# A change to a kernel

A Trainium2 kernel in Tile for eight cores. Each change is traced through the code before it is run; then its result is given, and at the end why.

## The inputs

From the reference program:

~~~python
kernel_name = 'mk_seq_preln_d2_jaxref_r8_d6b3ec'
~~~

The reference program's inputs, by name, type and shape, before any split over the cores:

~~~text
L0_attn_x: bfloat16 [2, 1024, 128]
L0_attn_Wq: bfloat16 [16, 64, 128]
L0_attn_bq: bfloat16 [16, 64]
L0_attn_Wk: bfloat16 [16, 64, 128]
L0_attn_bk: bfloat16 [16, 64]
L0_attn_Wv: bfloat16 [16, 64, 128]
L0_attn_bv: bfloat16 [16, 64]
L0_attn_proj: bfloat16 [1024, 128]
L0_ffn_W: bfloat16 [128, 128]
L0_ffn_Wp: bfloat16 [32, 128]
L0_ffn_bp: bfloat16 [32]
L0_ffn_sim: bfloat16 [32, 4]
L0_ffn_temp: bfloat16 [1]
L0_ffn_Wd0: bfloat16 [1, 128]
L0_ffn_Wu0: bfloat16 [128, 1]
L0_ffn_Wd1: bfloat16 [2, 128]
L0_ffn_Wu1: bfloat16 [128, 2]
L0_ffn_Wd2: bfloat16 [4, 128]
L0_ffn_Wu2: bfloat16 [128, 4]
L0_ffn_Wd3: bfloat16 [8, 128]
L0_ffn_Wu3: bfloat16 [128, 8]
L1_attn_W_k: bfloat16 [128, 128]
L1_attn_W_v: bfloat16 [128, 128]
L1_attn_W_o: bfloat16 [128, 128]
L1_ffn_Wr1: bfloat16 [128, 32]
L1_ffn_br1: bfloat16 [32]
L1_ffn_Wr2: bfloat16 [32, 8]
L1_ffn_br2: bfloat16 [8]
L1_ffn_Ws1: bfloat16 [128, 512]
L1_ffn_bs1: bfloat16 [512]
L1_ffn_Ws2: bfloat16 [512, 128]
L1_ffn_bs2: bfloat16 [128]
L1_ffn_We1: bfloat16 [8, 128, 512]
L1_ffn_be1: bfloat16 [8, 512]
L1_ffn_We2: bfloat16 [8, 512, 128]
L1_ffn_be2: bfloat16 [8, 128]
~~~

## The kernel

This version passes the check below. Parts that the changes do not touch are left out, as marked.

~~~python
import numpy as np
from contextlib import ExitStack
import concourse.bass as bass
from concourse import mybir
from concourse.masks import make_identity
F32 = mybir.dt.float32
BF16 = mybir.dt.bfloat16
F16 = mybir.dt.float16
ACTF = mybir.ActivationFunctionType
ALU = mybir.AluOpType
AX = mybir.AxisListType
EPS = 1e-5
GROUPS = [list(range(8))]
def input_shard_spec():
    heads = ("core_b", "hbm")
    return {
        "L0_attn_x": ("core_a", None, None),
        "L0_attn_Wq": (heads, None, None),
        "L0_attn_Wk": (heads, None, None),
        "L0_attn_Wv": (heads, None, None),
        "L0_attn_bq": (heads, None),
        "L0_attn_bv": (heads, None),
    }
class _Once:
    def __init__(self, pool):
        self.pool, self.tiles = pool, {}
    def tile(self, shape, dt, name):
        if name not in self.tiles:
            self.tiles[name] = self.pool.tile(shape, dt, name=name)
        return self.tiles[name]
def kernel(tc, ins, outs):
    with ExitStack() as ctx:
        _kernel(ctx, tc, ins, outs)
def _kernel(ctx, tc, ins, outs):
    nc = tc.nc
    out = outs[0]
    sb = _Once(ctx.enter_context(tc.tile_pool(name="sb", bufs=1)))
    psS = ctx.enter_context(tc.tile_pool(name="psS", bufs=2, space=bass.MemoryType.PSUM))
    psZ = ctx.enter_context(tc.tile_pool(name="psZ", bufs=1, space=bass.MemoryType.PSUM))
    psM = ctx.enter_context(tc.tile_pool(name="psM", bufs=2, space=bass.MemoryType.PSUM))
    pP = ctx.enter_context(tc.tile_pool(name="pP", bufs=6))
    nc.scalar.preload_act_table_set("natural_log_exp_and_others")
    def after(inst, earlier):
        tc.add_manual_dep(inst.ins, earlier.ins.name,
                          mybir.DependencyInfo(mybir.DependencyClass.NoSync, mybir.DependencyReason.DATA), reason="order")
    def sps(shape, dt=F32):
        return psS.tile(shape, dt, name="s_ps", tag="s")
    def mps(shape, dt=F32):
        return psM.tile(shape, dt, name="m_ps", tag="m")
    x = ins["L0_attn_x"]
    xb = sb.tile([128, 8, 128], BF16, name="xb")
# ... lines 52 to 54 left out
    pj = sb.tile([128, 16, 128], BF16, name="pj")
    wqkv = sb.tile([128, 3, 2, 128], BF16, name="wqkv")
    for i, nme in enumerate(("Wq", "Wk", "Wv")):
        nc.sync.dma_start(out=wqkv[:, i], in_=ins["L0_attn_" + nme][:, :, :].rearrange("(a two) d e -> (two d) a e", two=2))
    bqT = sb.tile([128, 2], BF16, name="bqT")
    with nc.allow_non_contiguous_dma(reason="small"):
        nc.sync.dma_start(out=bqT[:], in_=ins["L0_attn_bq"][:, :].rearrange("(a two) d -> (two d) a", two=2))
    bvT = sb.tile([128, 2], BF16, name="bvT")
# ... lines 63 to 65 left out
    wb1 = sb.tile([128, 128], BF16, name="wb1")
    nc.sync.dma_start(out=wb1[:], in_=ins["L0_ffn_W"][:, :])
    wb2 = sb.tile([64, 128], BF16, name="wb2")
    wu = sb.tile([128, 32], BF16, name="wu")
# ... lines 70 to 72 left out
    ident = sb.tile([128, 128], BF16, name="ident")
    make_identity(nc, ident[:])
    nmask = sb.tile([128, 128], BF16, name="nmask")
# ... lines 76 to 78 left out
    identh = sb.tile([128, 128], F16, name="identh")
    nc.gpsimd.tensor_copy(out=identh[:], in_=ident[:])
    sim = sb.tile([32, 4], BF16, name="sim")
    bp = sb.tile([32, 1], BF16, name="bp")
    temp = sb.tile([32, 1], BF16, name="temp")
    bpb = sb.tile([128, 32], BF16, name="bpb")
# ... lines 85 to 91 left out
        with nc.allow_non_contiguous_dma(reason="small"):
            nc.sync.dma_start(out=wu[:, 8 * g:8 * g + r], in_=ins[f"L0_ffn_Wu{g}"][:, :])
    for r in range(2):
        nc.sync.dma_start(out=pj[64 * r:64 * r + 64], in_=ins["L0_attn_proj"][:, :].rearrange("(j d) e -> d j e", d=64))
    xo = sb.tile([128, 2, 128], BF16, name="xo")
    xov = x[0, bass.ds((pid_sp % 4) * 256, 256), :].rearrange("(h u) d -> h u d", h=4)
    for j in range(2):
        for a in range(2):
            nc.sync.dma_start(out=xo[64 * j + 32 * a:64 * j + 32 * a + 32, :, :],
                              in_=xov[2 * a + j].rearrange("(k u) d -> u k d", k=2))
    wc = sb.tile([128, 3, 128], BF16, name="wc")
    for i, nme in enumerate(("L1_attn_W_k", "L1_attn_W_v", "L1_attn_W_o")):
        nc.sync.dma_start(out=wc[:, i, :], in_=ins[nme][:, :])
    wkc = sb.tile([16, 128], BF16, name="wkc")
    nc.sync.dma_start(out=wkc[:], in_=ins["L1_attn_W_k"][bass.ds(pid_sp * 16, 16), :])
    w1 = sb.tile([128, 9, 512], BF16, name="w1")
    w1b = sb.tile([128, 9, 512], BF16, name="w1b")
    w2 = sb.tile([128, 9, 4, 128], BF16, name="w2")
    nc.sync.dma_start(out=w1[:, 0:8, :], in_=ins["L1_ffn_We1"][:, :, :].rearrange("e c i -> c e i"))
    nc.sync.dma_start(out=w1[:, 8, :], in_=ins["L1_ffn_Ws1"][:, :])
    nc.sync.dma_start(out=w1b[:, 0:8, :], in_=ins["L1_ffn_We1"][:, 127, :].partition_broadcast(128))
    nc.sync.dma_start(out=w1b[:, 8, :], in_=ins["L1_ffn_Ws1"][127, :].partition_broadcast(128))
    wr1 = sb.tile([128, 32], BF16, name="wr1")
    wr1b = sb.tile([128, 32], BF16, name="wr1b")
    nc.sync.dma_start(out=wr1[:], in_=ins["L1_ffn_Wr1"][:, :])
    nc.sync.dma_start(out=wr1b[:], in_=ins["L1_ffn_Wr1"][127, :].partition_broadcast(128))
    wr2 = sb.tile([33, 8], BF16, name="wr2")
    nc.sync.dma_start(out=wr2[0:32, :], in_=ins["L1_ffn_Wr2"][:, :])
    nc.sync.dma_start(out=wr2[32:33, :], in_=ins["L1_ffn_br2"][:].unsqueeze(0))
    b2 = sb.tile([9, 128], BF16, name="b2")
    nc.sync.dma_start(out=b2[0:8, :], in_=ins["L1_ffn_be2"][:, :])
    nc.sync.dma_start(out=b2[8:9, :], in_=ins["L1_ffn_bs2"][:].unsqueeze(0))
    nc.sync.dma_start(out=w2[:, 0:8, :, :], in_=ins["L1_ffn_We2"][:, :, :].rearrange("e (p k) c -> p e k c", k=4))
    nc.sync.dma_start(out=w2[:, 8, :, :], in_=ins["L1_ffn_Ws2"][:, :].rearrange("(p k) c -> p k c", k=4))
    mhalf = sb.tile([128, 1], F32, name="mhalf")
    nc.vector.memset(mhalf[:], -0.5)
    epsc = sb.tile([128, 1], F32, name="epsc")
    nc.vector.memset(epsc[:], EPS)
    V = sb.tile([128, 8, 4, 65], F16, name="V")
    nc.gpsimd.memset(V[:, :, :, 64:65], 1.0)
    bdm = sb.tile([128, 128], BF16, name="bdm")
    nc.gpsimd.memset(bdm[:], 1.0)
    bdv = bdm[:].rearrange("p (b k) -> p b k", k=8)
    nc.gpsimd.affine_select(out=bdv, in_=bdv, pattern=[[-8, 16], [0, 8]], compare_op=ALU.is_ge,
                            fill=0.0, base=0, channel_multiplier=1)
    nc.gpsimd.affine_select(out=bdv, in_=bdv, pattern=[[8, 16], [0, 8]], compare_op=ALU.is_ge,
                            fill=0.0, base=7, channel_multiplier=-1)
    ones32 = sb.tile([32, 32], F32, name="ones32")
    nc.gpsimd.memset(ones32[:], 1.0)
    KA = sb.tile([128, 32, 32], BF16, name="KA")
    QA = sb.tile([128, 32, 32], BF16, name="QA")
    KT = sb.tile([128, 1024], BF16, name="KT")
    QTz = [sb.tile([128, 1024], BF16, name=f"QTz{g}") for g in range(4)]
    nc.gpsimd.memset(KA[:], 0.0)
    nc.gpsimd.memset(KA[:, :, 10:12], 1.0)
    nc.gpsimd.memset(QA[:], 0.0)
    nc.gpsimd.memset(QA[:, :, 8:10], 1.0)
    for g in range(4):
        nc.gpsimd.memset(QTz[g][:], 0.0)
    perm = sb.tile([128, 2, 256], F32, name="perm")
    nc.gpsimd.memset(perm[:], 0.0)
    permv = perm[:].rearrange("p k (a j u) -> p k j a u", a=2, j=2)
    for j in range(2):
        for k in range(2):
            nc.gpsimd.tensor_copy(out=permv[:, k, j, :, 32 * k:32 * k + 32],
                                  in_=ident[:, 64 * j:64 * j + 64].rearrange("p (a u) -> p a u", a=2))
    def rstd_act(rs, var):
        nc.scalar.activation(rs, var, ACTF.Ln, bias=epsc[:])
        return nc.scalar.activation(rs, rs, ACTF.Exp, scale=-0.5)
    rs_exp = [None, None]
    xn = sb.tile([128, 8, 128], F16, name="xn")
    xnT = sb.tile([128, 1024], F16, name="xnT")
    A16 = sb.tile([128, 2, 2, 128], F16, name="A16")
    cb = sb.tile([128, 2, 2], F32, name="cb")
    wvT = sb.tile([128, 256], BF16, name="wvT")
    qT = [sb.tile([128, 1024], F16, name=f"qT{h}") for h in range(4)]
    x1 = [sb.tile([128, 128], F32, name=f"x1_{k}") for k in range(2)]
    zn = [sb.tile([128, 8, 2, 64], F16, name=f"zn{a}") for a in range(2)]
    bvf = sb.tile([128, 2], F32, name="bvf")
    nc.gpsimd.tensor_copy(out=bvf[:], in_=bvT[:])
    zs2 = [sb.tile([128, n], F16, name=f"zs{m}") for m, n in enumerate((1024, 1024))]
    dens = sb.tile([128, 4, 8], F32, name="dens")
    warm = sb.tile([128, 512], BF16, name="warm")
    nc.vector.memset(warm[:], 0.0)
    w_ps = psZ.tile([128, 512], F32, name="w_ps", tag="z1")
    for _ in range(9):
        nc.tensor.matmul(w_ps[:], lhsT=warm[:, 0:128], rhs=warm[:], start=True, stop=True)
    xT0 = [None]
    def a_ln(q):
        st = sb.tile([128, 4, 6], F32, name=f"stA{q}")
        mv = sb.tile([128, 4, 2], F32, name=f"mvA{q}")
        rs = sb.tile([128, 4], F32, name=f"rsA{q}")
        nm = sb.tile([128, 4], F32, name=f"nmA{q}")
        for k in range(4):
            nc.vector.bn_stats(out=st[:, k, :], in_=xb[:, 4 * q + k, :])
        for k in range(4):
            nc.vector.bn_aggr(out=mv[:, k, :], in_=st[:, k, :])
        rs_exp[q] = rstd_act(rs[:], mv[:, :, 1])
        nm_op = nc.vector.scalar_tensor_tensor(out=nm[:], in0=mv[:, :, 0], scalar=-1.0, in1=rs[:], op0=ALU.mult, op1=ALU.mult)
        if q == 1:
            after(nm_op, xT0[0])
        for k in range(4):
            if k != 3:
                norm[q] = nc.vector.tensor_scalar(out=xn[:, 4 * q + k, :], in0=xb[:, 4 * q + k, :], scalar1=rs[:, k:k + 1],
                                        scalar2=nm[:, k:k + 1], op0=ALU.mult, op1=ALU.add)
            else:
                nc.scalar.activation(xn[:, 4 * q + k, :], xb[:, 4 * q + k, :], ACTF.Identity, scale=rs[:, k:k + 1],
                                     bias=nm[:, k:k + 1])
    norm = [None, None]
    def a_transpose(q):
        t_ps = mps([128, 512], F16)
        for k in range(4):
            nc.tensor.transpose(t_ps[:, 128 * k:128 * (k + 1)], xn[:, 4 * q + k, :], identh[:])
        if q == 0:
            xT0[0] = nc.vector.tensor_copy(out=xnT[:, 0:512], in_=t_ps[:])
        else:
            nc.vector.tensor_copy(out=xnT[:, 512:1024], in_=t_ps[:])
    def a_weights():
        a_ps = [sps([128, 256]) for _ in range(2)]
        for j in range(2):
            r = slice(64 * j, 64 * j + 64)
            for a in range(2):
                nc.tensor.matmul(a_ps[j][:, 128 * a:128 * a + 128], lhsT=wqkv[r, 0, a, :], rhs=wqkv[r, 1, a, :],
                                 start=True, stop=True)
            after(nc.scalar.copy(out=A16[:, j].rearrange("p a f -> p (a f)"), in_=a_ps[j][:]), rs_exp[0])
        c_ps = [mps([128, 2]) for _ in range(2)]
        for j in range(2):
            r = slice(64 * j, 64 * j + 64)
            for a in range(2):
                nc.tensor.matmul(c_ps[j][:, a:a + 1], lhsT=wqkv[r, 1, a, :], rhs=bqT[r, a:a + 1], start=True, stop=True)
            nc.scalar.copy(out=cb[:, j], in_=c_ps[j][:])
    def a_wv():
        wv_ps = mps([128, 256], BF16)
        for a in range(2):
            nc.tensor.transpose(wv_ps[:, 128 * a:128 * a + 128], wqkv[:, 2, a, :], ident[:])
        nc.vector.tensor_copy(out=wvT[:], in_=wv_ps[:])
    def make_q(h, o, act):
        q_ps = psZ.tile([128, 512], F32, name="q_ps", tag="z1") if h == 1 and o == 0 else mps([128, 512])
        sl = slice(512 * o, 512 * o + 512)
        nc.tensor.matmul(q_ps[:], lhsT=A16[:, h % 2, h // 2, :], rhs=xnT[:, sl], start=True, stop=True)
        c = cb[:, h % 2, h // 2:h // 2 + 1]
        if act:
            nc.scalar.activation(qT[h][:, sl], q_ps[:], ACTF.Identity, bias=c)
        else:
            nc.vector.tensor_scalar(out=qT[h][:, sl], in0=q_ps[:], scalar1=c, scalar2=None, op0=ALU.add)
    def make_v(k2):
        v_ps = mps([128, 2, 256])
        for o in range(2):
            nc.tensor.matmul(v_ps[:, o, :], lhsT=xnT[:, 256 * k2 + 128 * o:256 * k2 + 128 * o + 128], rhs=wvT[:],
                             start=True, stop=True)
        dst = V[:, 2 * k2:2 * k2 + 2, :, 0:64]
        src = v_ps[:].rearrange("p o (h d) -> p o h d", h=4)
        if k2 % 2 == 0:
            nc.scalar.copy(out=dst, in_=src)
        else:
            nc.vector.tensor_copy(out=dst, in_=src)
    NB = [(0, 4), (4, 4)]
    CH = [(0, slice(0, 128)), (1, slice(0, 128))]
    PIECES = [[[(0, 0, 4, 0), (1, 1, 4, 512), (3, 3, 4, 896)], [(2, 2, 4, 0)]],
# ... lines 251 to 253 left out
    identf = sb.tile([128, 128], F32, name="identf")
    mxs = sb.tile([128, 32], F32, name="mxs")
    nmx = sb.tile([32, 128], F32, name="nmx")
    def row_max():
        nc.vector.tensor_copy(out=identf[:], in_=ident[:])
        for h in range(4):
            for blk in range(8):
                s_ps = sps([128, 1024])
                n = 128 * blk + 128
                for o in range(0, n, 512):
                    w = min(512, n - o)
                    nc.tensor.matmul(s_ps[:, o:o + w], lhsT=qT[h][:, 128 * blk:128 * blk + 128], rhs=xnT[:, o:o + w],
                                     start=True, stop=(o + w < n), skip_group_check=True)
                nc.tensor.matmul(s_ps[:, n - 128:n], lhsT=nmask[:], rhs=ident[:], start=False, stop=True, skip_group_check=True)
                nc.vector.tensor_reduce(out=mxs[:, 8 * h + blk:8 * h + blk + 1], in_=s_ps[:, 0:n], axis=AX.X, op=ALU.max)
        t_ps = mps([32, 128])
        nc.tensor.matmul(t_ps[:], lhsT=mxs[:], rhs=identf[:], start=True, stop=True)
        nc.vector.tensor_scalar(out=nmx[:], in0=t_ps[:], scalar1=-1.0, scalar2=None, op0=ALU.mult)
    def scores(h, pieces):
        s_ps = sps([128, 1024])
        for i, lo, hi, o in pieces:
            nc.tensor.matmul(s_ps[:, o:o + 128 * (hi - lo)], lhsT=xnT[:, 128 * i:128 * i + 128],
                             rhs=qT[h][:, 128 * lo:128 * hi], start=True, stop=(i != lo), skip_group_check=True)
            if i == lo:
                nc.tensor.matmul(s_ps[:, o:o + 128], lhsT=ident[:], rhs=nmask[:], start=False, stop=True, skip_group_check=True)
            if safe[0]:
                for blk in range(lo, hi):
                    row = 8 * h + blk
                    nc.tensor.matmul(s_ps[:, o + 128 * (blk - lo):o + 128 * (blk - lo) + 128],
                                     lhsT=identf[0:32, row:row + 1].to_broadcast([32, 128]), rhs=nmx[:],
                                     start=False, stop=True, skip_group_check=True)
        used = max(o + 128 * (hi - lo) for _, lo, hi, o in pieces)
        p_sb = pP.tile([128, 1024], BF16, name="p_sb", tag="p")
        nc.scalar.activation(p_sb[:, 0:used], s_ps[:, 0:used], ACTF.Exp, scale=0.125)
        return p_sb
    def pv(m, h, part, p_sb, z):
        first = part == 0
        b0 = NB[m][0]
        for i, lo, hi, o in PIECES[m][part]:
            for sblk in range(hi - 1, lo - 1, -1):
                nc.tensor.matmul(z[:, sblk - b0, :], lhsT=p_sb[:, o + 128 * (sblk - lo):o + 128 * (sblk - lo) + 128],
                                 rhs=V[:, i, h, :], start=first, stop=False, skip_group_check=True)
                first = False
    def znorm(m, h, z):
        b0, nb = NB[m]
        d = dens[:, h, b0:b0 + nb]
        nc.vector.tensor_copy(out=d, in_=z[:, 0:nb, 64])
        rd = pP.tile([128, 4], F32, name="rd", tag="rd")
        nc.vector.reciprocal(out=rd[:, 0:nb], in_=d)
        nc.vector.tensor_tensor(out=zn[h // 2][:, b0:b0 + nb, h % 2, :], in0=z[:, 0:nb, 0:64],
                                in1=rd[:, 0:nb].unsqueeze(2).to_broadcast([128, nb, 64]), op=ALU.mult)
    zt_mm = [None, None]
    q_mm, qa_done, qt_mm = [None, None], [None, None], [None, None]
    def ztrans(m, a):
        b0, nb = NB[m]
        t_ps = mps([128, 512], F16)
        for k in range(nb):
            zt_mm[m] = nc.tensor.transpose(t_ps[:, 128 * k:128 * k + 128], zn[a][:, b0 + k].rearrange("p j d -> p (j d)"), identh[:])
        w = 128 * nb
        nc.vector.tensor_scalar(out=zs2[m][:, w * a:w * a + w], in0=t_ps[:, 0:w], scalar1=bvf[:, a:a + 1], scalar2=None, op0=ALU.add)
    def bps(m, shape, dt=F32):
        return mps(shape, dt) if m == 0 else psZ.tile(shape, dt, name="b_ps", tag="z1")
    projected = [False] * 2
    def proj(m):
        k, r = CH[m]
        o_ps = bps(m, [128, 128])
        for j16 in range(16):
            for j in range(2):
                q = slice(64 * j, 64 * j + 64)
                mm = nc.tensor.matmul(o_ps[q, :], lhsT=zs2[m][q, j16::16], rhs=pj[q, j16, :],
                                      start=(j16 == 0), stop=(j16 == 15), tile_position=(64 * j, 64 * j))
                if m == 1 and j16 + j == 0:
                    after(mm, q_mm[0])
            if j16 % 4 == 3 and j16 < 15:
                yield
        st = nc.vector.scalar_tensor_tensor(out=x1[k][:], in0=o_ps[:], scalar=0.125, in1=xo[:, k, :],
# ... lines 330 to 333 left out
    RB = 196
    rhsB = sb.tile([128, RB], F16, name="rhsB")
    biasB = sb.tile([128, 36], F32, name="biasB")
    wuT = sb.tile([32, 128], BF16, name="wuT")
    wcT = sb.tile([128, 3, 128], BF16, name="wcT")
    G = sb.tile([128, 128], BF16, name="G")
    wkcT = sb.tile([128, 16], BF16, name="wkcT")
    def prep_weights():
        simf = sb.tile([32, 4], F32, name="simf")
        sq = sb.tile([32, 4], F32, name="simsq")
# ... lines 344 to 347 left out
        nrm = sb.tile([32, 4], F32, name="nrm")
        nc.vector.tensor_scalar(out=nrm[:], in0=n_ps[:], scalar1=1e-24, scalar2=None, op0=ALU.max)
        nc.scalar.activation(nrm[:], nrm[:], ACTF.Ln)
        nc.scalar.activation(nrm[:], nrm[:], ACTF.Exp, scale=-0.5)
        sc = sb.tile([32, 1], F32, name="sc")
        nc.gpsimd.tensor_scalar(out=sc[:], in0=temp[:], scalar1=float(np.log(1.0 / 0.01)), scalar2=None, op0=ALU.min)
        nc.scalar.activation(sc[:], sc[:], ACTF.Exp)
        bp128 = sb.tile([32, 128], BF16, name="bp128")
        nc.gpsimd.tensor_copy(out=bp128[:], in_=bp[:].to_broadcast([32, 128]))
        simn = sb.tile([32, 4], F16, name="simn")
# ... lines 358 to 370 left out
        yield
        s_ps = mps([128, 8])
        nc.tensor.matmul(s_ps[:, 0:4], lhsT=wb2[0:32, :], rhs=simn[:], start=True, stop=True)
        nc.tensor.matmul(s_ps[:, 4:8], lhsT=bp128[:], rhs=simn[:], start=True, stop=True)
        nc.vector.tensor_copy(out=rhsB[:, 160:164], in_=s_ps[:, 0:4])
        nc.vector.tensor_copy(out=biasB[:, 32:36], in_=s_ps[:, 4:8])
        nc.gpsimd.tensor_copy(out=biasB[:, 0:32], in_=bpb[:])
        yield
    def prep_c():
# ... lines 380 to 388 left out
        mg = sb.tile([128, 128], BF16, name="mg")
# ... lines 390 to 395 left out
    def prep_ffn():
        subs = [nc.gpsimd.tensor_tensor(out=wr1[:], in0=wr1[:], in1=wr1b[:], op=ALU.subtract)]
        nc.sync.dma_start(out=wr1[127:128, :], in_=ins["L1_ffn_br1"][:].unsqueeze(0))
        for e in range(9):
            subs.append(nc.gpsimd.tensor_tensor(out=w1[:, e, :], in0=w1[:, e, :], in1=w1b[:, e, :], op=ALU.subtract))
        for sub in subs:
            tc.add_manual_dep(sub.ins, qa_copy[0].ins.name,
                              mybir.DependencyInfo(mybir.DependencyClass.NoSync, mybir.DependencyReason.DATA), reason="late")
        nc.sync.dma_start(out=w1[127:128, 0:8, :], in_=ins["L1_ffn_be1"][:, :].unsqueeze(0))
        nc.sync.dma_start(out=w1[127:128, 8, :], in_=ins["L1_ffn_bs1"][:].unsqueeze(0))
    x2 = sb.tile([128, 2, 128], F32, name="x2")
    x2nT = [sb.tile([128, 128], BF16, name=f"x2nT{m}") for m in range(2)]
    every = [sb.tile([128, 8, 128], BF16, name=f"every{m}") for m in range(2)]
    def lnorm(src, dst, r, tag):
        st = sb.tile([128, 6], F32, name=f"st_{tag}")
        mv = sb.tile([128, 2], F32, name=f"mv_{tag}")
        rs = sb.tile([128, 1], F32, name=f"rs_{tag}")
        nc.vector.bn_stats(out=st[r], in_=src)
        nc.vector.bn_aggr(out=mv[r], in_=st[r])
        nc.vector.tensor_scalar(out=rs[r], in0=mv[r, 1:2], scalar1=EPS, scalar2=None, op0=ALU.add)
        nc.gpsimd.tensor_tensor(out=rs[r], in0=rs[r], in1=mhalf[r], op=ALU.pow)
        nc.vector.tensor_scalar(out=dst, in0=src, scalar1=mv[r, 0:1], scalar2=rs[r], op0=ALU.subtract, op1=ALU.mult)
    t2_mm = [None, None]
    def stage_b(m):
# ... lines 420 to 422 left out
        x1n = sb.tile([128, 128], F16, name=f"x1n{m}")
        lnorm(xk[r], x1n[r], r, f"b{m}")
        yield
        yield
        t_ps = bps(m, [128, 128], F16)
        mm = nc.tensor.transpose(t_ps[:, 0:n], x1n[r], identh[r, r])
        if m == 1:
            after(mm, qt_mm[0])
        x1nT = sb.tile([128, 128], F16, name=f"x1nT{m}")
        nc.vector.tensor_copy(out=x1nT[:, 0:n], in_=t_ps[:, 0:n])
        yield
        b_ps = bps(m, [128, RB])
        nc.tensor.matmul(b_ps[r], lhsT=x1nT[:, 0:n], rhs=rhsB[:], start=True, stop=True)
        pr = sb.tile([128, 36], F32, name=f"pr{m}")
        nc.vector.tensor_tensor(out=pr[r], in0=b_ps[r, 128:164], in1=biasB[r], op=ALU.add)
        psq = sb.tile([128, 32], F32, name=f"psq{m}")
        pn = sb.tile([128, 1], F32, name=f"pn{m}")
        nc.gpsimd.tensor_tensor(out=psq[r], in0=pr[r, 0:32], in1=pr[r, 0:32], op=ALU.mult)
        nc.vector.tensor_reduce(out=pn[r], in_=psq[r], axis=AX.X, op=ALU.add)
        mx = sb.tile([128, 1], F32, name=f"mxb{m}")
        nc.vector.tensor_reduce(out=mx[r], in_=pr[r, 32:36], axis=AX.X, op=ALU.max)
        lg = sb.tile([128, 4], F32, name=f"lg{m}")
        nc.vector.tensor_scalar(out=lg[r], in0=pr[r, 32:36], scalar1=mx[r], scalar2=None, op0=ALU.subtract)
        gate = sb.tile([128, 4], F32, name=f"gate{m}")
        nc.vector.tensor_scalar(out=gate[r], in0=pr[r, 32:36], scalar1=mx[r], scalar2=None, op0=ALU.is_ge)
        hd = sb.tile([128, 32], BF16, name=f"hd{m}")
# ... lines 449 to 453 left out
        ex = sb.tile([128, 4], F32, name=f"ex{m}")
        se = sb.tile([128, 1], F32, name=f"se{m}")
        nc.scalar.activation(ex[r], lg[r], ACTF.Exp, scale=pn[r], accum_out=se[r])
        nc.vector.tensor_tensor(out=xk[r], in0=xk[r], in1=b_ps[r, 0:128], op=ALU.add)
        yield
        h_ps = bps(m, [32, 128], BF16)
        hdT = sb.tile([32, 128], BF16, name=f"hdT{m}")
        nc.tensor.transpose(h_ps[:, 0:n], hd[r], ident[r, r])
        nc.vector.tensor_copy(out=hdT[:, 0:n], in_=h_ps[:, 0:n])
        yield
        l_ps = bps(m, [128, 128])
        nc.tensor.matmul(l_ps[r], lhsT=hdT[:, 0:n], rhs=wuT[:], start=True, stop=True)
        nc.vector.reciprocal(out=se[r], in_=se[r])
        nc.vector.scalar_tensor_tensor(out=x2[r, k, :], in0=l_ps[r], scalar=se[r], in1=xk[r], op0=ALU.mult, op1=ALU.add)
        x2n = sb.tile([128, 128], BF16, name=f"x2n{m}")
        lnorm(x2[r, k, :], x2n[r], r, f"c{m}")
        yield
        yield
        t2_ps = bps(m, [128, 128], BF16)
        t2_mm[m] = nc.tensor.transpose(t2_ps[:, 0:n], x2n[r], ident[r, r])
        nc.vector.tensor_copy(out=x2nT[m][:], in_=t2_ps[:, 0:n])
        with tc.collective(replica_groups=GROUPS, shared_outs=[every[m][:]], sems=1) as cc:
            (recv,) = cc.sems
            inc = cc.remote_dma_broadcast_einops(every[m][:], x2nT[m][:], remote_sem=recv, repeat="R p f -> S p R f")
            cc.wait_inc(recv, inc, acquire=[every[m][:]])
        yield
    qa_copy = [None]
    def c_prep(m):
        b0, nb = NB[m]
        q_ps = bps(m, [128, 4, 2, 16])
        for c in range(nb):
            for b in range(2):
                mm = q_mm[m] = nc.tensor.matmul(q_ps[:, c, b, :], lhsT=every[m][:, 4 * b + c, :], rhs=wkcT[:], start=True, stop=True)
                if c + b == 0:
                    after(mm, zt_mm[1])
        KAf = KA[:, 4 * b0:4 * (b0 + nb)]
        QAf = QA[:, 4 * b0:4 * (b0 + nb)]
        nc.vector.tensor_copy(out=KAf[:, :, 0:8], in_=q_ps[:, 0:nb].rearrange("p c b (h k) -> p (c b h) k", h=2))
        qa_copy[0] = nc.gpsimd.tensor_copy(out=QAf[:, :, 0:8], in_=KAf[:, :, 0:8])
        sqt = sb.tile([128, 16, 8], F32, name=f"sqt{m}")[:, 0:4 * nb]
        nc.vector.tensor_tensor(out=sqt, in0=KAf[:, :, 0:8], in1=KAf[:, :, 0:8], op=ALU.mult)
        ssq = sb.tile([128, 16], F32, name=f"ssq{m}")[:, 0:4 * nb]
        nc.vector.tensor_reduce(out=ssq, in_=sqt, axis=AX.X, op=ALU.add)
        nc.vector.tensor_scalar(out=KAf[:, :, 8], in0=ssq, scalar1=-0.5, scalar2=None, op0=ALU.mult)
        nc.vector.scalar_tensor_tensor(out=KAf[:, :, 9], in0=ssq, scalar=-0.5, in1=KAf[:, :, 8],
                                       op0=ALU.mult, op1=ALU.subtract)
        qa_done[m] = nc.vector.tensor_copy(out=QAf[:, :, 10:12], in_=KAf[:, :, 8:10])
        yield
        yield
        kt_ps = mps([128, 512], BF16) if m == 0 else sps([128, 512], BF16)
        qt_ps = sps([128, 512], BF16) if m == 0 else bps(m, [128, 512], BF16)
        for c in range(nb):
            mm = nc.tensor.transpose(kt_ps[:, 128 * c:128 * c + 128], KAf[:, 4 * c:4 * c + 4].rearrange("p g k -> p (g k)"), ident[:])
            qt_mm[m] = nc.tensor.transpose(qt_ps[:, 128 * c:128 * c + 128], QAf[:, 4 * c:4 * c + 4].rearrange("p g k -> p (g k)"), ident[:])
        w = 128 * nb
        sl = slice(128 * b0, 128 * b0 + w)
        nc.vector.tensor_copy(out=KT[:, sl], in_=kt_ps[:, 0:w])
        for g in range(4):
            r = slice(32 * g, 32 * g + 32)
            if g % 2:
                nc.vector.tensor_copy(out=QTz[g][r, sl], in_=qt_ps[r, 0:w])
            else:
                nc.scalar.copy(out=QTz[g][r, sl], in_=qt_ps[r, 0:w])
        ready[m] = True
        yield
    csc = float(2.0 / np.sqrt(8.0))
    cx = [None, None]
    hold = [None]
    def c_exp(pieces):
        s_ps = sps([128, 1024])
        for g, i, lo, hi, o in pieces:
            nc.tensor.matmul(s_ps[:, o:o + 128 * (hi - lo)], lhsT=KT[:, 128 * i:128 * i + 128],
                             rhs=QTz[g][:, 128 * lo:128 * hi], start=True, stop=True)
        used = max(o + 128 * (hi - lo) for _, _, lo, hi, o in pieces)
        e = pP.tile([128, 1024], BF16, name="e_sb", tag="e", bufs=12)
        nc.scalar.activation(e[:, 0:used], s_ps[:, 0:used], ACTF.Exp, scale=csc)
        return e
    def pvmm(g, kblk, lo, hi, rhs, start=False):
        r = slice(32 * g, 32 * g + 32)
        t = cx[lo // 4]
        lo4 = lo % 4
        mm = nc.tensor.matmul(t[r, 128 * lo4:128 * (lo4 + hi - lo)], lhsT=KA[:, 4 * kblk + g, :], rhs=rhs,
                         start=start, stop=False, skip_group_check=True, tile_position=(0, 32 * g))
        if hold[0]:
            after(mm, hold[0])
    def transposes(e, cols, dst):
        t_ps = mps([128, 1024], BF16)
        for m, o in enumerate(cols):
            mm = nc.tensor.transpose(t_ps[:, 128 * m:128 * m + 128], e[:, o:o + 128], ident[:])
            if hold[0]:
                after(mm, hold[0])
        nc.vector.tensor_copy(out=dst, in_=t_ps[:, 0:128 * len(cols)])
    clock = [0]
    due = []
    sides = []
    def side_step():
        for gen in list(sides):
            try:
                next(gen)
            except StopIteration:
                sides.remove(gen)
    def tick():
        for item in [d for d in due if d[0] <= clock[0]]:
            due.remove(item)
            item[1]()
        side_step()
        clock[0] += 1
    def later(lag, fn):
        due.append((clock[0] + lag, fn))
        due.sort(key=lambda d: d[0])
    ready = [False] * 2
    def need(m):
        while not ready[m]:
            tick()
    def triangle4(b0):
        need(b0 // 4)
        es, ets = {}, {}
        late = []
        for g in range(4):
            es[g] = c_exp([(g, b0, b0, b0 + 4, 0), (g, b0 + 1, b0 + 1, b0 + 4, 512), (g, b0 + 3, b0 + 3, b0 + 4, 896)])
            ets[g] = pP.tile([128, 1024], BF16, name="et_sb", tag="et", bufs=8)
            def tr(g=g):
                transposes(es[g], [128, 256, 640, 384, 768], ets[g][:, 0:640])
            if b0 or g < 2:
                later(2, tr)
            else:
                late.append(tr)
            tick()
        e2 = c_exp([(g, b0 + 2, b0 + 2, b0 + 4, 256 * g) for g in range(4)])
        et2 = pP.tile([128, 1024], BF16, name="et_sb", tag="et", bufs=8)
        def tr2():
            transposes(e2, [128, 384, 640, 896], et2[:, 0:512])
        if b0:
            later(2, tr2)
        else:
            late.append(tr2)
        def up():
            for i, o in ((0, 0), (1, 512), (3, 896)):
                for g in range(4):
                    pvmm(g, b0 + i, b0 + i, b0 + 4, es[g][:, o:o + 128 * (4 - i)], start=(b0 == 0 and i == 0))
            for g in range(4):
                pvmm(g, b0 + 2, b0 + 2, b0 + 4, e2[:, 256 * g:256 * g + 256])
        def low():
            for j, hi, o in ((1, 1, 0), (2, 2, 128), (3, 2, 384)):
                for g in range(4):
                    pvmm(g, b0 + j, b0, b0 + hi, ets[g][:, o:o + 128 * hi])
            for g in range(4):
                pvmm(g, b0 + 3, b0 + 2, b0 + 3, et2[:, 128 * g:128 * g + 128])
        if b0 == 0:
            return late, up, low
        later(2, up)
        later(3, low)
        tick()
    def rect4(i0, first):
        need(1)
        es, ets = {}, {}
        for g in range(4):
            es[g] = c_exp([(g, i0 + i, 4, 8, 512 * i) for i in range(2)])
            ets[g] = pP.tile([128, 1024], BF16, name="et_sb", tag="et", bufs=8)
            later(2, lambda g=g: transposes(es[g], [512 * i + 128 * j for j in range(4) for i in range(2)], ets[g][:]))
            if g < 3:
                tick()
        def up():
            for i in range(2):
                for g in range(4):
                    pvmm(g, i0 + i, 4, 8, es[g][:, 512 * i:512 * i + 512], start=(first and i == 0))
        def low():
            for j in range(4):
                for g in range(4):
                    pvmm(g, 4 + j, i0, i0 + 2, ets[g][:, 256 * j:256 * j + 256])
        later(2, up)
        later(3, low)
        tick()
    def chunk_gen(m):
        yield
        yield from proj(m)
        yield from stage_b(m)
        sent[m] = True
    def ztrans_gen(m, h):
        ztrans(m, h // 2)
        if h == 3:
            chunks[m] = chunk_gen(m)
            sides.append(chunks[m])
        yield
    pend = []
    chunks = {}
    sent = [False] * 2
    def flush():
        m, h, part, p_sb, z = pend.pop(0)
        pv(m, h, part, p_sb, z)
        if part == len(PIECES[m]) - 1:
            znorm(m, h, z)
            if h % 2 == 1:
                sides.append(ztrans_gen(m, h))
    extra = {
        (0, 0, 0): [lambda: make_v(0)],
        (0, 0, 1): [lambda: make_v(1), lambda: make_q(2, 0, False)],
        (0, 1, 0): [lambda: a_ln(1), lambda: make_q(3, 0, False)],
        (0, 1, 1): [lambda: a_transpose(1)],
        (0, 2, 0): [lambda: sides.append(prep_weights())],
        (0, 2, 1): [lambda: make_q(0, 1, True), lambda: make_v(2)],
        (0, 3, 0): [lambda: make_q(1, 1, False)],
        (0, 3, 1): [lambda: make_v(3)],
        (1, 0, 3): [lambda: make_q(2, 1, False)],
        (1, 1, 2): [lambda: make_q(3, 1, False)],
        (1, 2, 0): [lambda: sides.append(prep_c())],
    }
    okt = sb.tile([128, 32], F32, name="okt")
    okm = sb.tile([128, 1], F32, name="okm")
    okc = sb.tile([128, 1], BF16, name="okc")
    ones1 = sb.tile([128, 1], BF16, name="ones1")
    nc.gpsimd.memset(ones1[:], 1.0)
    flag = sb.tile([1, 1], mybir.dt.int32, name="flag")
    def unsafe_check():
        if safe[0]:
            return
        dv = dens[:].rearrange("p h k -> p (h k)")
        nc.vector.tensor_scalar(out=okt[:], in0=dv, scalar1=1e-26, scalar2=None, op0=ALU.is_ge)
        nc.vector.scalar_tensor_tensor(out=okt[:], in0=dv, scalar=1e34, in1=okt[:], op0=ALU.is_le, op1=ALU.mult)
        nc.vector.tensor_reduce(out=okm[:], in_=okt[:], axis=AX.X, op=ALU.min)
    def make_flag():
        if safe[0]:
            return
        nc.vector.tensor_reduce(out=okc[:], in_=crecv_t[0][:, :, 32], axis=AX.X, op=ALU.min)
        f_ps = mps([1, 1])
        nc.tensor.matmul(f_ps[:], lhsT=okc[:], rhs=ones1[:], start=True, stop=True)
        nc.vector.tensor_scalar(out=flag[:], in0=f_ps[:], scalar1=127.5, scalar2=None, op0=ALU.is_lt)
    crecv_t = [None]
    def front():
        if safe[0]:
            row_max()
        else:
            a_ln(0)
            a_weights()
            a_wv()
            a_transpose(0)
            make_q(0, 0, True)
            make_q(1, 0, False)
        for m in range(2):
            for h in range(4):
                z = psZ.tile([128, NB[m][1], 65], F32, name=f"z_ps{h % 2}", tag=f"z{h % 2}")
                for part in range(len(PIECES[m])):
                    p_sb = scores(h, PIECES[m][part])
                    if len(pend) >= 2:
                        flush()
                    pend.append((m, h, part, p_sb, z))
                    if not safe[0]:
                        for fn in extra.get((m, h, part), []):
                            fn()
                    tick()
        flush()
        tick()
        flush()
        while sides[-1] is not chunks.get(1):
            side_step()
        prep0 = c_prep(0)
        next(prep0)
        while not projected[1]:
            next(chunks[1])
        for _ in prep0:
            pass
        while not sent[1]:
            side_step()
        cx[0] = psZ.tile([128, 512], F32, name="cx0", tag="z0")
        hold[0] = t2_mm[1]
        late, up, low = triangle4(0)
        with tc.high_priority(150):
            prep1 = c_prep(1)
            next(prep1)
        hold[0] = q_mm[1]
        for fn in late:
            fn()
        hold[0] = None
        with tc.high_priority(150):
            for _ in prep1:
                pass
        later(0, up)
        later(1, low)
        unsafe_check()
        cx[1] = psZ.tile([128, 512], F32, name="cx1", tag="z1")
        rect4(0, True)
        rect4(2, False)
        if not safe[0]:
            prep_ffn()
        triangle4(4)
        while due:
            tick()
    def back():
        csend = sb.tile([128, 8, 33], BF16, name="csend")
        crecv = sb.tile([128, 8, 33], BF16, name="crecv")
        csv = csend[:, :, 0:32].rearrange("p (b c) (f h k) -> p b c f h k", b=2, f=2, h=2)
        for f in range(2):
            ctxT = sb.tile([128, 512], BF16, name=f"ctxT{f}")
            if f == 0:
                nc.vector.tensor_copy(out=ctxT[:], in_=cx[f][:])
            else:
                nc.scalar.copy(out=ctxT[:], in_=cx[f][:])
            cn_ps = mps([128, 4, 128], BF16)
            for c in range(4):
                mm = nc.tensor.transpose(cn_ps[:, c, :], ctxT[:, 128 * c:128 * c + 128], ident[:])
            cnv = cn_ps[:].rearrange("p c (g k) -> p c g k", g=4)
            rden = sb.tile([128, 4, 4], F32, name=f"rden{f}")
# ... lines 756 to 759 left out
        d_ps = psZ.tile([128, 512], F32, name="d_ps", tag="z1")
        def keep_busy(n, earlier):
            for _ in range(n):
                d = nc.tensor.matmul(d_ps[:], lhsT=warm[:, 0:128], rhs=warm[:], start=True, stop=True)
                after(d, earlier)
            return d
# ... lines 766 to 771 left out
        x3 = sb.tile([128, 2, 128], F32, name="x3")
        x3nT = sb.tile([128, 256], BF16, name="x3nT")
        wgt = sb.tile([128, 2, 9], F32, name="wgt")
        y = sb.tile([128, 2, 128], F32, name="y")
        crc = sb.tile([128, 2, 8, 16], BF16, name="crc")
# ... lines 777 to 780 left out
        ctb = sb.tile([128, 256], BF16, name="ctb")
        nc.vector.tensor_copy(out=ctb[:], in_=ct_ps[:])
        ao_ps = mps([128, 2, 128])
        t_ps = mps([128, 256], BF16)
        x3n = sb.tile([128, 2, 128], BF16, name="x3n")
        for k in range(2):
# ... lines 787 to 789 left out
        y_ps = psZ.tile([128, 2, 128], F32, name="y_ps", tag="z0")
# ... lines 791 to 797 left out
        st = sb.tile([128, 2, 6], F32, name="st_d")
        mv = sb.tile([128, 2, 2], F32, name="mv_d")
        rs = sb.tile([128, 2], F32, name="rs_d")
# ... lines 801 to 810 left out
        for k in range(2):
            nc.tensor.transpose(t_ps[:, 128 * k:128 * (k + 1)], x3n[:, k, :], ident[:])
        tokv = x3nT[:].rearrange("p (a j u) -> p j a u", a=2, j=2)
        for k in range(2):
            nc.vector.tensor_copy(out=tokv[:, :, :, 32 * k:32 * k + 32],
                                  in_=t_ps[:, 128 * k:128 * k + 128].rearrange("p (j a u) -> p j a u", j=2, a=2))
        chain = [None]
        def mm_chained(first, *args, **kw):
            m = nc.tensor.matmul(*args, **kw)
            if first:
                if chain[0] is not None:
                    after(m, chain[0])
            else:
                chain[0] = m
        def ffn_in(e):
            h_ps = sps([128, 4, 256])
            w1v = w1[:, e, :].rearrange("p (i k) -> p k i", k=4)
            for k in range(4):
                mm_chained(k == 0, h_ps[:, k, :], lhsT=w1v[:, k, :], rhs=x3nT[:], start=True, stop=True)
            hs = pP.tile([128, 4, 256], BF16, name="hs", tag="hs", bufs=6)
            nc.scalar.activation(hs[:], h_ps[:], ACTF.Silu)
            return hs
        def ffn_out(e, hs):
            ye_ps = psZ.tile([128, 2, 128], F32, name="ye_ps", tag="z1") if e % 3 == 0 else mps([128, 2, 128])
# ... lines 835 to 838 left out
            for t in range(2):
                if e == 0:
                    nc.vector.tensor_scalar(out=y[:, t, :], in0=ye_ps[:, t, :], scalar1=wgt[:, t, e:e + 1], scalar2=None,
                                            op0=ALU.mult)
                else:
                    nc.vector.scalar_tensor_tensor(out=yb[:, t, :] if e == 7 else y[:, t, :], in0=ye_ps[:, t, :],
                                                   scalar=wgt[:, t, e:e + 1], in1=y[:, t, :], op0=ALU.mult, op1=ALU.add)
            if e == 4:
                nc.vector.tensor_tensor(out=y[:], in0=y[:], in1=y_ps[:], op=ALU.add)
        def ffn_shared(hs):
            for t in range(2):
                for k in range(4):
                    mm_chained(k + t == 0, y_ps[:, t, :], lhsT=hs[:, k, t::2], rhs=w2[:, 8, k, :], start=False, stop=False,
                               skip_group_check=True)
        def ffn_bias():
            wgb = sb.tile([128, 2, 9], BF16, name="wgb")
            nc.vector.tensor_copy(out=wgb[:], in_=wgt[:])
            wt_ps = mps([9, 2, 128], BF16)
            for k in range(2):
                nc.tensor.transpose(wt_ps[:, k, :], wgb[:, k, :], ident[:])
            wgT = sb.tile([9, 2, 128], BF16, name="wgT")
            nc.vector.tensor_copy(out=wgT[:], in_=wt_ps[:])
            for t in range(2):
                mm_chained(t == 0, y_ps[:, t, :], lhsT=wgT[:, t, :], rhs=b2[:], start=False, stop=False, skip_group_check=True)
        r_ps = mps([32, 256])
        nc.tensor.matmul(r_ps[:], lhsT=wr1[:], rhs=x3nT[:], start=True, stop=True)
        r1T = sb.tile([33, 256], BF16, name="r1T")
# ... lines 866 to 870 left out
        top = sb.tile([128, 2, 8], F32, name="top8")
        for k in range(2):
            nc.vector.max(out=top[:, k, :], in_=g_ps[:, k, :])
        ge = sb.tile([128, 2, 8], F32, name="ge")
        nc.vector.tensor_tensor(out=ge[:], in0=top[:], in1=top[:, :, 0:1].to_broadcast([128, 2, 8]), op=ALU.subtract)
        th = sb.tile([128, 2, 8], F32, name="thd")
        nc.scalar.activation(th[:], ge[:], ACTF.Tanh, scale=0.5)
        is1 = sb.tile([128, 2, 8], F32, name="is1")
        is2 = sb.tile([128, 2, 8], F32, name="is2")
# ... lines 880 to 884 left out
        sg = sb.tile([128, 2], F32, name="sgd")
        nc.vector.tensor_reduce(out=sg[:], in_=ge[:], axis=AX.X, op=ALU.add)
        nc.vector.reciprocal(out=sg[:], in_=sg[:])
        df = sb.tile([128, 2], F32, name="dfd")
        ww = sb.tile([128, 2, 2], F32, name="wwd")
        nc.vector.tensor_tensor(out=df[:], in0=ge[:, :, 0], in1=ge[:, :, 1], op=ALU.subtract)
        nc.vector.tensor_tensor(out=df[:], in0=df[:], in1=sg[:], op=ALU.mult)
        nc.scalar.activation(ww[:, :, 1], df[:], ACTF.Tanh, scale=0.25)
        nc.vector.tensor_scalar(out=ww[:, :, 0], in0=ww[:, :, 1], scalar1=-0.5, scalar2=0.5, op0=ALU.mult, op1=ALU.add)
        nc.gpsimd.memset(wgt[:, :, 8:9], 1.0)
# ... lines 895 to 897 left out
        yb = sb.tile([128, 2, 128], BF16, name="yb")
# ... lines 899 to 909 left out
        fin = sb.tile([128, 8, 2, 128], BF16, name="fin")
# ... lines 911 to 914 left out
        for b in range(2):
            ov = out[b, :, :].rearrange("(c p t) d -> p c (t d)", p=128, t=2)
            eng = nc.sync if b == 0 else nc.scalar
            eng.dma_start(out=ov, in_=fin[:, 4 * b:4 * b + 4].rearrange("p c f d -> p c (f d)"))
    front()
# ... lines 920 to 931 left out
~~~

## The check

Each version is built for the chip and then run in the instruction-level simulator with its race detector on. The run must end, and the outputs must be finite and agree with the reference within bounds. A version can fail by a data race, a semaphore race, a deadlock, NaN or inf, wrong values, a read of memory that it has not written, or a refusal by the build. The simulator fills memory that was never written with NaN and refuses most reads of bytes that still belong to an earlier tile. Tile gives a tile its slot at its first write; tiles of one tag take their slots in the order in which the code first writes them, while other ready work may be reordered; a deadlock over slots is found when the kernel is built.

## Change 1, to the kernel above

~~~diff
--- before.py
+++ after.py
@@ -141,13 +141,11 @@
     KA = sb.tile([128, 32, 32], BF16, name="KA")
     QA = sb.tile([128, 32, 32], BF16, name="QA")
     KT = sb.tile([128, 1024], BF16, name="KT")
-    QTz = [sb.tile([128, 1024], BF16, name=f"QTz{g}") for g in range(4)]
+    QT = sb.tile([128, 1024], BF16, name="QT")
     nc.gpsimd.memset(KA[:], 0.0)
     nc.gpsimd.memset(KA[:, :, 10:12], 1.0)
     nc.gpsimd.memset(QA[:], 0.0)
     nc.gpsimd.memset(QA[:, :, 8:10], 1.0)
-    for g in range(4):
-        nc.gpsimd.memset(QTz[g][:], 0.0)
     perm = sb.tile([128, 2, 256], F32, name="perm")
     nc.gpsimd.memset(perm[:], 0.0)
     permv = perm[:].rearrange("p k (a j u) -> p k j a u", a=2, j=2)
@@ -508,12 +506,7 @@
         w = 128 * nb
         sl = slice(128 * b0, 128 * b0 + w)
         nc.vector.tensor_copy(out=KT[:, sl], in_=kt_ps[:, 0:w])
-        for g in range(4):
-            r = slice(32 * g, 32 * g + 32)
-            if g % 2:
-                nc.vector.tensor_copy(out=QTz[g][r, sl], in_=qt_ps[r, 0:w])
-            else:
-                nc.scalar.copy(out=QTz[g][r, sl], in_=qt_ps[r, 0:w])
+        nc.scalar.copy(out=QT[:, sl], in_=qt_ps[:, 0:w])
         ready[m] = True
         yield
     csc = float(2.0 / np.sqrt(8.0))
@@ -522,8 +515,9 @@
     def c_exp(pieces):
         s_ps = sps([128, 1024])
         for g, i, lo, hi, o in pieces:
-            nc.tensor.matmul(s_ps[:, o:o + 128 * (hi - lo)], lhsT=KT[:, 128 * i:128 * i + 128],
-                             rhs=QTz[g][:, 128 * lo:128 * hi], start=True, stop=True)
+            r = slice(32 * g, 32 * g + 32)
+            nc.tensor.matmul(s_ps[:, o:o + 128 * (hi - lo)], lhsT=KT[r, 128 * i:128 * i + 128],
+                             rhs=QT[r, 128 * lo:128 * hi], start=True, stop=True, tile_position=(32 * g, 0))
         used = max(o + 128 * (hi - lo) for _, _, lo, hi, o in pieces)
         e = pP.tile([128, 1024], BF16, name="e_sb", tag="e", bufs=12)
         nc.scalar.activation(e[:, 0:used], s_ps[:, 0:used], ACTF.Exp, scale=csc)
@@ -542,7 +536,10 @@
             mm = nc.tensor.transpose(t_ps[:, 128 * m:128 * m + 128], e[:, o:o + 128], ident[:])
             if hold[0]:
                 after(mm, hold[0])
-        nc.vector.tensor_copy(out=dst, in_=t_ps[:, 0:128 * len(cols)])
+        src = t_ps[:, 0:128 * len(cols)]
+        if len(dst.shape) == 4:
+            src = src.rearrange("p (a j s) -> p a j s", a=dst.shape[1], j=dst.shape[2])
+        nc.vector.tensor_copy(out=dst, in_=src)
     clock = [0]
     due = []
     sides = []
@@ -606,21 +603,22 @@
         tick()
     def rect4(i0, first):
         need(1)
-        es, ets = {}, {}
-        for g in range(4):
-            es[g] = c_exp([(g, i0 + i, 4, 8, 512 * i) for i in range(2)])
-            ets[g] = pP.tile([128, 1024], BF16, name="et_sb", tag="et", bufs=8)
-            later(2, lambda g=g: transposes(es[g], [512 * i + 128 * j for j in range(4) for i in range(2)], ets[g][:]))
-            if g < 3:
-                tick()
+        es = {}
+        ets = [pP.tile([128, 2, 4, 2, 128], BF16, name="etr_sb", tag="etr", bufs=4) for _ in range(2)]
+        for i in range(2):
+            for p in range(2):
+                es[p, i] = c_exp([(2 * p + gg, i0 + i, 4, 8, 512 * gg) for gg in range(2)])
+                later(2, lambda i=i, p=p: transposes(es[p, i], [128 * j for j in range(8)], ets[p][:, :, :, i, :]))
+                if i + p < 2:
+                    tick()
         def up():
             for i in range(2):
                 for g in range(4):
-                    pvmm(g, i0 + i, 4, 8, es[g][:, 512 * i:512 * i + 512], start=(first and i == 0))
+                    pvmm(g, i0 + i, 4, 8, es[g // 2, i][:, 512 * (g % 2):512 * (g % 2) + 512], start=(first and i == 0))
         def low():
             for j in range(4):
                 for g in range(4):
-                    pvmm(g, 4 + j, i0, i0 + 2, ets[g][:, 256 * j:256 * j + 256])
+                    pvmm(g, 4 + j, i0, i0 + 2, ets[g // 2][:, g % 2, j].rearrange("p i s -> p (i s)"))
         later(2, up)
         later(3, low)
         tick()
~~~

### Trace

**Step 1. The hunks in order.**
- Allocation: four zeroed `QTz[g]` tiles become one `QT`, [128, 1024] BF16. The four GpSimd memsets go.
- `c_prep`: four quadrant copies out of `qt_ps` become one `nc.scalar.copy(out=QT[:, sl], ...)`.
- `c_exp`: operands become `KT[r, ...]` and `QT[r, ...]` with r = 32g..32g+31 and `tile_position=(32 * g, 0)`. Output is still in `s_ps`, two banks of tag "s".
- `transposes`: a 4-D `dst` gets a rearranged source.
- `rect4`: exp tiles are keyed (p, i). Transposed tiles move to new tag "etr", [128, 2, 4, 2, 128] BF16, bufs=4. `up` and `low` are re-indexed.

**Step 2. Is all of QT written before it is read, with nothing lost from the zeros?** For m = 0, sl = 0:512; for m = 1, sl = 512:1024. In each, `qt_ps` receives four [128, 128] transposes, so the copy reads 128 × 512 written BF16 elements. `triangle4(0)` reads columns 0:512 after `need(0)`. `rect4` and `triangle4(4)` read 512:1024 after `need(1)`. Tile orders each read behind the copy. The old zeros masked the other three groups in a 128-row contraction. The new contraction covers only rows 32g..32g+31, the 32 k values of group g from `"p g k -> p (g k)"`. The sum is the same, and no reader of `QTz` remains in the printed code.

**Step 3. Operand legality.** Each matmul has K = 32, M = 128 and N ≤ 512, with both inputs starting at partition 0, 32, 64 or 96. The output starts at partition 0, so position (32g, 0) agrees with both. ScalarE may read BF16 from PSUM, and the copy writes SBUF. Legal.

**Step 4. Indexing in `rect4`.** Take p = 1, i = 0, i0 = 0. Pieces are (2, 0, 4, 8, 0) and (3, 0, 4, 8, 512), so `used` = 1024. Transpose columns are 0, 128, ..., 896; position 4·gg + j holds group 2 + gg, query block 4 + j. The source viewed as [128, 2, 4, 128] matches `ets[p][:, :, :, i, :]`. `low` for g = 3, j = 2 reads `ets[1][:, 1, 2]`, [128, 2, 128], flattened to 256 columns ordered i then s. The old slice was `256 * j`, also i then s. Last trip p = 1, i = 1 fills the other half. `up` for g = 3 takes `es[1, i][:, 512:1024]`, which is group 3. The 2-D destinations `[:, 0:640]` and `[:, 0:512]` skip the new branch. Values agree.

**Step 5. Timing of the deferred calls.** Ticks occur after (i, p) = (0,0), (0,1) and (1,0), since i + p < 2, and once at the end: four, as before. The last transpose is due at clock c+2, queued before `up` at c+2, with `low` at c+3. Both halves of each `ets[p]` are therefore written before `low` reads them. Defaults `i=i, p=p` fix the closure values.

**Step 6. Slots and space.** In one pass of `front()`, tag "etr" has two tiles per call and two calls: four tiles for four slots, so no wait among them. Tag "et" now serves 5 + 5 tiles over 8 slots; the ninth waits on `low` of `triangle4(0)`, traced early in `rect4(0)`. Tag "e" still sees 5 + 4 + 4 + 5 tiles over 12 slots. Growth is 4 × 4096 bytes for "etr" minus 6144 for the query tiles, so 10,240 bytes. The full total has left-out lines; the large printed tiles come to about 160 KiB, well below 208 KiB. PSUM stays 4 + 2 + 2 = 8 banks.

**Step 7. Can two row tiles write one PSUM bank together?** An `s_ps` tile has 1024 fp32 columns: columns 0..511 are its first bank, 512..1023 its second. In `triangle4(0)` with g = 1 the pieces sit at 0, 512 and 896, all from row tile 32. The second bank takes two writes from the same row tile, so that call is clean. In `rect4` the pieces are at `512 * gg`: for p = 0, row tile 0 in the first bank, row tile 32 in the second; for p = 1, row tile 64 in the first bank, row tile 96 in the second. Clean.

**Step 8. The call the diff leaves alone.** `e2 = c_exp([(g, b0 + 2, b0 + 2, b0 + 4, 256 * g) for g in range(4)])` gives, at b0 = 0:
- g = 0: columns 0..255, first bank, row tile (0, 0)
- g = 1: columns 256..511, first bank, row tile (32, 0)
- g = 2: columns 512..767, second bank, row tile (64, 0)
- g = 3: columns 768..1023, second bank, row tile (96, 0)

Each output spans all 128 partitions, so g = 0 and g = 1 share one bank in all four quadrants, as do g = 2 and g = 3. Before the change all four used the full 128-row array and ran in one order. Now each uses a distinct 32-row strip.

**Step 9. Does anything order those pairs?** "PSUM — Partial Sum Buffer" in the Trainium skill states that different row tiles may not access one PSUM bank at the same time, that software must synchronise them, and that two such writes raise a collision (measured at 4 or more columns per matmul). "TensorE: Matmul & The Clock Gate" puts the starts of matmuls on distinct row groups about 4 ns apart, so 256-column streams overlap almost completely. Completion in program order does not help, since the harm is in the overlap. Tile gives two TensorE instructions only queue order, which does not cover row tiles. `c_exp` has no `after`, and even that edge is NoSync. The exp waits for all four and separates none from another. Disjoint columns do not save the pair, because the conflict is per bank.

**Step 10. Do other tiled matmuls contradict this?** `proj` uses (64j, 64j) with outputs in `o_ps[q, :]`: the two row tiles write different quadrants. `pvmm` uses (0, 32g): column tiles over one full row range. `a_weights` gives each 64-row half its own `a_ps[j]` and `c_ps[j]`. None has different row tiles in one bank × quadrant, so `e2` is the new case.

**Step 11. Remaining places.** Slot reuse of "s" is separated by the exp's read. The left-out lines of `ffn_out`, `prep_c`, `prep_weights`, `proj` and `stage_b` do not alter `e2`.

**Step 12. Weighing.** Layout, values, slots and space close. The open fault is `e2`, met first in `triangle4(0)` and again in `triangle4(4)`: neighbouring matmuls from row tiles 0 and 32, then 64 and 96, write one bank with no wait between. It does not depend on a rare schedule. The forecast is a PSUM bank conflict reported as a data race; the doubt is whether the detector follows row tiles inside TensorE.

Verdict before the run: it fails with a data race (chance of passing: 17 in 100).

### Result

The version failed with a data race.

~~~text
concourse.bass_interp.WorkerRaceCondition: Worker process crashed during simulation: 1 (exit code 1), 2 (exit code 1), 3 (exit code 1), 4 (exit code 1), 5 (exit code 1), 6 (exit code 1), 7 (exit code 1), 8 (exit code 1)
Worker 1 raised bass_rust.PsumBankConflict: PSUM bank conflict (core 0): PE WRITE(s_ps_1043) and the earlier PE WRITE(s_ps_1043) both use PSUM bank 2, partitions 0-31, and nothing orders them: the earlier instruction is PE instruction #797 and engine PE is only synchronized with PE instructions through #785. PSUM collision: two Tensor Engine matmuls from different row tiles (stationary operands at SBUF partitions 0 and 32, tiling mode 32x128) write the same PSUM bank quadrant (partitions 0-127 and 0-127) without ordering. The PE array runs different row tiles of one tiling mode concurrently; o [cut]
Prior Instruction I-1044 :  PE Matmult wait:S[Activation_88]>=47 out=[dt.float32@s_ps_1043_set:[[1024, 128], [1, 256]]] in=[dt.bfloat16@QT_206_set+256:[[1024, 32], [1, 256]], dt.bfloat16@KT_205_set+256:[[1024, 32], [1, 128]]] start_tensor_calc=True stop_tensor_calc=True tile_size=(32, 128) tile_position=(0, 0) ldweights=False  layer=timed_kernel
Current Instruction I-1045 :  PE Matmult out=[dt.float32@s_ps_1043_set+256:[[1024, 128], [1, 256]]] in=[dt.bfloat16@QT_206_set+33024:[[1024, 32], [1, 256]], dt.bfloat16@KT_205_set+33024:[[1024, 32], [1, 128]]] start_tensor_calc=True stop_tensor_calc=True tile_size=(32, 128) tile_position=(32, 0) ldweights=False  layer=timed_kernel
Prior Instruction Traceback:
File "kernel.py", line 33, in kernel
_kernel(ctx, tc, ins, outs)
File "kernel.py", line 917, in _kernel
front()
File "kernel.py", line 717, in front
late, up, low = triangle4(0)
~~~

## Trying a fix

Steps 8 and 9 found it: I-1044 (QT and KT offset 256, row tile 0) and I-1045 (offset 33024, row tile 32) are groups 0 and 1 of `e2`, at columns 0 and 256 of `s_ps_1043`, both in PSUM bank 2. The message is cut after "concurrently; o".

~~~diff
--- before.py
+++ after.py
@@ -523,4 +523,17 @@
         nc.scalar.activation(e[:, 0:used], s_ps[:, 0:used], ACTF.Exp, scale=csc)
         return e
+    def c_exp_pairs(i, lo, hi):
+        w = 128 * (hi - lo)
+        e = pP.tile([128, 1024], BF16, name="e_sb", tag="e", bufs=12)
+        for p in range(2):
+            s_ps = sps([128, 1024])
+            for gg in range(2):
+                g = 2 * p + gg
+                r = slice(32 * g, 32 * g + 32)
+                nc.tensor.matmul(s_ps[:, 512 * gg:512 * gg + w], lhsT=KT[r, 128 * i:128 * i + 128],
+                                 rhs=QT[r, 128 * lo:128 * hi], start=True, stop=True, tile_position=(32 * g, 0))
+            nc.scalar.activation(e[:, 2 * w * p:2 * w * p + 2 * w].rearrange("p (b s) -> p b s", b=2),
+                                 s_ps[:].rearrange("p (b s) -> p b s", b=2)[:, :, 0:w], ACTF.Exp, scale=csc)
+        return e
     def pvmm(g, kblk, lo, hi, rhs, start=False):
         r = slice(32 * g, 32 * g + 32)
@@ -577,5 +590,5 @@
                 late.append(tr)
             tick()
-        e2 = c_exp([(g, b0 + 2, b0 + 2, b0 + 4, 256 * g) for g in range(4)])
+        e2 = c_exp_pairs(b0 + 2, b0 + 2, b0 + 4)
         et2 = pP.tile([128, 1024], BF16, name="et_sb", tag="et", bufs=8)
         def tr2():
~~~

Each bank of an `s_ps` tile now takes one row tile: groups 0 and 1 in one tile, 2 and 3 in the next. The exp reads only the 256 written columns of each bank, and `e2` keeps its layout and its single slot of tag "e". Each triangle takes one more tile of tag "s", freed by its own exp, so no slot cycle appears. The remaining doubt is a second fault in the later, unreached `rect4` code. Chance of passing: 86 in 100.

The patched version passed the check.

The run confirms that the patched `e2`, and the rest of the change behind it, passes the check; it was not run on a chip. The patch cures the fault: no bank of an `s_ps` tile receives two row tiles. It keeps row tiling, `QT` and the `rect4` layout. It gives up the single `s_ps` tile and single exp for all four groups of `e2`, taking two of each per triangle. The printed code shows no other place to mend.

## Why change 1 failed

The rule that decides the case is in the Trainium skill's page "PSUM — Partial Sum Buffer": different row tiles may not access one PSUM bank × quadrant at the same time, and software must order them. TensorE queue order does not.

Before the change, the full 128-row contraction against the zero-padded `QTz[g]` protected these lines: all four matmuls used one row tile, so sharing a bank was harmless.

A chip would be exposed too: that page measured error 1004 for such writes at 4 or more columns. This kernel on a chip: not run.

The trace in hindsight. The forecast matches the result in kind and in place. Steps 8 and 9 decided it, and both hold. The recounts hold: three ticks inside the loops of `rect4` plus one at its end, 4 × 4096 − 6144 = 10,240 bytes, and 4 + 2 + 2 = 8 banks. The result settles the doubt of step 12, since the detector does follow row tiles inside TensorE. The patched version passes with the `rect4` layout and tag "etr" unchanged, which supports steps 4 to 7. The space total in step 6 and the remark in step 11 rested partly on left-out lines.

To carry over. When a helper's matmuls change from full-height contraction to row tiles, list for every caller, the unedited ones included, which row tile writes which 2 KiB PSUM bank and quadrant; disjoint columns and queue order do not separate two row tiles.
